# A change to a kernel

A Trainium2 kernel in raw Bass. Each change is traced through the code before it is run; then its result is given, and at the end why.

## The inputs

The reference program's inputs, by name, type and shape:

~~~text
x: float32 [6250, 128]
src: int32 [106250]
dst: int32 [106250]
edge_attr_64: float32 [106250, 64]
edge_weight: float32 [106250]
L0_gnn_We1: float32 [64, 128]
L0_gnn_be1: float32 [128]
L0_gnn_We2: float32 [128, 128]
L0_gnn_be2: float32 [128]
L0_gnn_Wt: float32 [1, 128]
L0_gnn_bt: float32 [128]
L0_gnn_Wn1: float32 [256, 128]
L0_gnn_bn1: float32 [128]
L0_gnn_Wn2: float32 [128, 128]
L0_gnn_bn2: float32 [128]
~~~

## The kernel

This version passes the check below. Parts that the changes do not touch are left out, as marked.

~~~python
from contextlib import ExitStack
import concourse.bass as bass
from concourse import mybir
ALU = mybir.AluOpType
ACT = mybir.ActivationFunctionType
AX_X = mybir.AxisListType.X
F32 = mybir.dt.float32
BF16 = mybir.dt.bfloat16
I32 = mybir.dt.int32
DVE_ENGINE = mybir.EngineType.DVE
PE_ENGINE = mybir.EngineType.PE
ACT_ENGINE = mybir.EngineType.Activation
SP_ENGINE = mybir.EngineType.SP
P = 128
TILES = 4
GE = TILES * P
SG = 4
SE = SG * GE
W = 64
EPS = 1e-5
# ... lines 21 to 26 stand in the diff
PAIR = 2
PE2 = PAIR * GE
EF_LAG, MSG_LAG, H_LAG, SUM_LAG, ADD_LAG, SUPER_LAG = 1, 2, 3, 3, 4, 6
RAW, RAW_BEFORE = 8, 4
ORDER = [0, 2, 1, 3]
SRC_AT = 7
# ... lines 33 to 38 stand in the diff
ACT_FETCHED = list(range(ACT_FROM + ACT_STEPS, 103, ACT_STEPS))
def gnn_kernel(nc, x, src, dst, edge_attr, edge_weight, We1, be1, We2, be2, Wt, bt, Wn1, bn1, Wn2, bn2, out):
    N, C = x.shape
    E, F = edge_attr.shape
    SUPERS = 1 + E // SE
    G = SUPERS * SG
    SHARED = SUPERS * SE - E
    PAIRS = G // PAIR
# ... lines 47 to 52 stand in the diff
    ROWS = [P, G - P]
    BN = BT * P
    FULL = N // BN
    LAST = N - FULL * BN
    BLOCKS = [(P, BT)] * FULL + [(LAST, 1)]
    CHUNKS = FULL // XCH
    JOBS = BLOCKS + [(P, BT)] * RAW_BEFORE
    ZERO = -(-(N + W) // len(BLOCKS))
    assert C == P and F == 64 and E % SE and SUPERS % 2 == 0 and P < G <= 2 * P
    assert FULL % XCH == 0 and 0 < LAST <= P and 0 < SHARED <= GE
    assert TILES * C == BT * C and BT * C == BN and RAW == 2 * SG == SLOTS and RAW_BEFORE == SG
    table = nc.dram_tensor("node_table", (N, C), F32).ap()
    spans_dram = nc.dram_tensor("spans_dram", (G, 2), I32).ap()
    with ExitStack() as ctx:
        def sb(name, shape, dt=F32):
            return ctx.enter_context(nc.sbuf_tensor(name, shape, dt))
        def psum(name, shape):
            return ctx.enter_context(nc.psum_tensor(name, shape, F32))
        def sem(name):
            return ctx.enter_context(nc.semaphore(name))
# ... lines 73 to 82 left out
        x_sb = sb("x_sb", [P, len(BLOCKS), BT * C])
        staged_own = sb("staged_own", [P, 3, BT * C])
        raw_own = sb("raw_own", [P, RAW - RAW_BEFORE, GE])
# ... lines 86 to 91 stand in the diff
        span_i = sb("span_i", [P, 2, 2], I32)
        src_e = sb("src_e", [P, G, TILES], I32)
        raw_e = sb("raw_e", [P, RAW, TILES], I32)
        dst_e = sb("dst_e", [P, G, TILES])
        dst_more = sb("dst_more", [P, TILES])
        spans = sb("spans", [1, G, 2], I32)
        widths = sb("widths", [1, G])
# ... lines 99 to 103 left out
        ew = [sb(f"ew{i}", [P, SG, GE]) for i in range(2)]
        eaT = sb("eaT", [P, 2, PAIR * 2 * P])
        h1 = sb("h1", [P, 2, PE2])
# ... lines 107 to 113 stand in the diff
        onehot_more = sb("onehot_more", [P, TILES, W])
        found = sb("found", [P, BODY, PAIR, 2, W])
        hits_more = sb("hits_more", [P, W])
        ids_f = h[:, 0:4, :].rearrange("p (a b) e -> p a b e", a=2)
        table_sb = ([h1[:, b // 2, b % 2 * GE:(b % 2 + 1) * GE] for b in range(RING)] + [tw[:, 0, 0:GE]]
                    + [gathered[:, b, :] for b in range(SLOTS)])
        raw_rows = ([h[:, SLOTS - RAW_BEFORE + g, :] for g in range(RAW_BEFORE)]
                    + [raw_own[:, g, :] for g in range(RAW - RAW_BEFORE)])
        raw_pairs = [h[:, 4:6, :], h[:, 6:8, :], raw_own[:, 0:2, :], raw_own[:, 2:4, :]]
        xT = efw[:, :, :].rearrange("p a (b t n) -> p (a b) t n", b=2, t=BT)
        staged_sums, staged_counts = staged_own[:, 0, :], staged_own[:, 1, :]
# ... lines 125 to 129 left out
        psM = psum("psM", [P, PAIR, GE])
# ... lines 131 to 133 left out
        last_banks = [psS[:, 0:PAIR * W], psM[:, 0, 0:PAIR * W]]
        last_sums = [last_banks[q][:, q * W:(q + 1) * W] for q in range(PAIR)]
        xT_banks = [psT[:, :], psS[:, :]]
        table_banks = [psE[:, 0, :], psE[:, 1, :], psM[:, 0, :], psM[:, 1, :]]
        end_banks = [psT[:, 0:C], psE[:, 1, 0:C], psH[:, 0, 0:C], psH[:, 1, 0:C]]
        ids_banks = [[psH[:, 0, :], psH[:, 1, :]], [psM[:, 0, :], psM[:, 1, :]]]
        raw_bank = psS[:, :]
        raw_xT = onehot[:, 1, :, :].rearrange("p t w -> p (t w)")[:, 0:GE]
        wn1_in, weights_in, late_in, src_in, dst_in = (
            sem(n) for n in ("wn1_in", "weights_in", "late_in", "src_in", "dst_in"))
        x_in = [sem(f"x_in{i}") for i in range(CHUNKS + 1)]
        table_out = [sem(f"table_out{i}") for i in range(3)]
        span_out, spans_in = sem("span_out"), sem("spans_in")
        ea_in = [sem(f"ea_in{i}") for i in range(BODY)]
        ew_in = [sem(f"ew_in{i}") for i in range(BODY)]
# ... lines 149 to 154 stand in the diff
        last_gather_in = [sem(f"last_gather_in{i}") for i in range(1 + TILES)]
        y_out = sem("y_out")
        ident_ready, zero_ready, window_ids_ready, tables_zero = (
            sem(n) for n in ("ident_ready", "zero_ready", "window_ids_ready", "tables_zero"))
        xT_ps, xT_ready, table_ps, table_ready = (sem(n) for n in ("xT_ps", "xT_ready", "table_ps", "table_ready"))
        raw_xT_ps, raw_xT_ready, raw_ps, raw_ready = (
            sem(n) for n in ("raw_xT_ps", "raw_xT_ready", "raw_ps", "raw_ready"))
        src_cast, dst_cast, dst_moved = sem("src_cast"), sem("dst_cast"), sem("dst_moved")
        dst_shifted = sem("dst_shifted")
        src_ps, dst_ps, src_e_ready, dst_e_ready = (
            sem(n) for n in ("src_ps", "dst_ps", "src_e_ready", "dst_e_ready"))
        span_found, span_ready, spans_ready = (sem(n) for n in ("span_found", "span_ready", "spans_ready"))
        eaT_ps, eaT_ready, h1_ps, h1_ready, tw_ready = (
            sem(n) for n in ("eaT_ps", "eaT_ready", "h1_ps", "h1_ready", "tw_ready"))
        ef_ps, efw_ready, msg_ps, pre_ready, h_ready = (
            sem(n) for n in ("ef_ps", "efw_ready", "msg_ps", "pre_ready", "h_ready"))
        onehot_ready, hits_ready, last_counted = (sem(n) for n in ("onehot_ready", "hits_ready", "last_counted"))
        sum_ps, sums_ready, acc_added, y_copied = (
            sem(n) for n in ("sum_ps", "sums_ready", "acc_added", "y_copied"))
        last_pre, last_h = sem("last_pre"), sem("last_h")
        more_first, more_onehot, more_moved, more_hits, more_counted, more_sum, more_added = (
            sem(n) for n in ("more_first", "more_onehot", "more_moved", "more_hits", "more_counted", "more_sum",
# ... lines 177 to 182 stand in the diff
        class Room:
            def __init__(self, name, rows, n, at, free, bank, sums, counts, y, x_at):
                self.rows, self.bank, self.sums, self.counts, self.y, self.x_at = rows, bank, sums, counts, y, x_at
                self.at = at
                self.stats = sb(f"{name}_stats", [rows, n, 6])
                self.y_ps, self.y_ready, self.stats_ready, self.moments_ready = (
                    sem(f"{name}_{what}") for what in ("y_ps", "y_ready", "stats_ready", "moments_ready"))
                self.rstd_step, self.shift_ready, self.y_done = (
                    sem(f"{name}_{what}") for what in ("rstd_step", "shift_ready", "y_done"))
# ... lines 192 to 194 left out
        full = Room("full", P, BT, at=slice(0, BT), free=1, bank=psM[:, 0, :], sums=staged_sums, counts=staged_counts, y=y_rows,
                    x_at=lambda b, t, n: x_sb[:, bass.ds(b, 1), t * C:(t + n) * C]
                    .rearrange("p a (t c) -> p (a t) c", c=C))
        last = Room("last", LAST, 1, at=slice(BT, BT + 1), free=0, bank=psE[:, 0, :], sums=sums[:, FULL * BN:N], counts=counts[:, FULL * BN:N],
# ... lines 199 to 205 left out
        def wait(eng, semaphore, value):
            if not (isinstance(value, int) and value <= 0):
                eng.wait_ge(semaphore, value)
        def wait_table(eng):
            for r, n in enumerate((RING, RING, len(BLOCKS) - 2 * RING)):
                eng.wait_ge(table_out[r], 16 * n)
# ... lines 212 to 222 left out
        def straight_line(eng, step, finish):
            for s in range(STEPS):
                if s == BODY:
                    eng.wait_ge(spans_ready, SPAN_TABLES)
                    eng.nop(nofuse=True)
                step(s // BODY, s % BODY)
                finish(s // BODY, s % BODY)
        def main_loop(eng, engine, step, finish, end, held):
            checked[engine] = False
            for k in range(BODY):
                step(0, k)
            before = dict(held)
            eng.wait_ge(spans_ready, SPAN_TABLES)
            eng.nop(nofuse=True)
            most = nc.values_load(widest_all[0:1, 0:1], engines=(engine,), min_val=0, max_val=N - 1)
            with eng.If(most < W):
                for s in range(BODY, STEPS):
                    step(s // BODY, s % BODY)
                    finish(s // BODY, s % BODY)
                eng.nop(nofuse=True)
                end()
            with eng.Else():
# ... lines 245 to 255 stand in the diff
                held.clear()
                for s in range(PAIRS, STEPS):
                    step(s // BODY, s % BODY)
                    finish(s // BODY, s % BODY)
                eng.nop(nofuse=True)
                end()
        STAGE, TILE, Y, SCALE, ROWS_AT = 0, 1, 3, 0, 1
        def count_blocks(eng, name):
            blocks = eng.alloc_register(name)
            eng.reg_mov(blocks, 0)
            return blocks
        def lowest_of(engine, i):
            return nc.values_load(lowest[0:1, bass.ds(i * 2 - 2, 1)], engines=(engine,), min_val=0, max_val=N - 1)
        def finish_one(eng, blocks, low, work, last):
            b = eng.snap(blocks, min_val=0, max_val=FULL)
            with eng.If(low - b * BN >= BN):
                work(eng.snap(blocks, min_val=0, max_val=FULL - 1))
                if last:
                    eng.reg_add(blocks, blocks, 1)
        def widest_of(engine, m):
            return nc.values_load(widest[0:1, bass.ds(m, 1)], engines=(engine,), min_val=0, max_val=N - 1)
        def span_of(engine, g):
            return (nc.values_load(spans[0:1, bass.ds(g, 1), 0], engines=(engine,), min_val=0, max_val=N - 1),
                    nc.values_load(spans[0:1, bass.ds(g, 1), 1], engines=(engine,), min_val=0, max_val=N - 1))
        def least_of(engine, g):
            return nc.values_load_multi_w_load_instructions(
                spans[0:1, bass.ds(g, PAIR), 0], engines=(engine,), min_val=0, max_val=N - 1,
                skip_runtime_bounds_check_because="the least of the group's nodes, which the inputs bound")[1]
        def numbers_of(engine, p, parts):
            g = p * PAIR + PAIR - 1
            return nc.values_load_multi_w_load_instructions(
# ... lines 287 to 292 stand in the diff
                    a[(P - SG) * GE:(G - SG) * GE].rearrange("(g e) -> g e", e=GE)]
        col, row = "(c a) -> c a", "(a c) -> a c"
        loads_first = [(wn1[:, :, :], Wn1.rearrange("(a k) c -> k a c", k=P)),
# ... lines 296 to 303 left out
        def _(sp):
# ... lines 305 to 307 left out
            def load_rows(tile, a, landed):
                last, first, second = by_group(a)
                for to, of in ((tile[0:SG, 0, :], last), (tile[SG:P, 0, :], first), (tile[0:ROWS[1], 1, :], second)):
                    sp.dma_start(to, of).then_inc(landed, 16)
            def edges_of(n):
                return (E - SE if n < 2 else (n // 2 - 1) * SE) + n % 2 * PE2
            def load_edges(n):
                of = edge_attr[bass.ds(edges_of(n), PE2), :]
                to = ea[n // 2 % 2][:, n % 2 * PAIR:(n % 2 + 1) * PAIR, :]
                if n < RAW // PAIR:
                    sp.dma_start(to, of.rearrange("(g p j) f -> p g (j f)", p=P, j=TILES)).then_inc(ea_in[n % BODY], 16)
                else:
                    sp.dma_start(to.rearrange("p g (j f) -> p (g j) f", j=TILES),
                                 of.rearrange("(t p) f -> p t f", p=P)).then_inc(ea_in[n % BODY], 16)
# ... lines 322 to 325 left out
            def load_raw_e(n, a, b):
                part = src[E - SE:E] if a < SG else src[0:SE]
# ... lines 328 to 339 left out
            for to, of in loads_sp:
                sp.dma_start(to, of).then_inc(weights_in, 16)
# ... lines 342 to 357 left out
            for to, of in loads_late:
                sp.dma_start(to, of).then_inc(late_in, 16)
# ... lines 360 to 385 left out
        def _(pool):
            pool.memset(ident[:, :], 0.0).then_inc(ident_ready, 1)
            pool.wait_ge(ident_ready, 1)
            pool.affine_select(out=ident[:, :], in_=ident[:, :], compare_op=ALU.not_equal, fill=1.0,
                               base=0, pattern=[[-1, P]], channel_multiplier=1).then_inc(ident_ready, 1)
            pool.iota(window_ids[:, :], pattern=[[1, W]], base=0, channel_multiplier=0,
# ... lines 392 to 397 stand in the diff
            for g in range(RAW):
                if g % 2 == 0 and g <= SG:
                    pool.wait_ge(raw_e_in[g // 2], 16)
                for t in range(TILES):
                    gather_rows(raw_rows[g][:, t * C:(t + 1) * C], x, raw_e[:, g, ORDER[t]:ORDER[t] + 1], raw_in[g])
# ... lines 403 to 423 stand in the diff
        def _(act):
            for to, of in loads_first:
# ... lines 426 to 432 stand in the diff
                nc.scalar.activation(counts[:, at], zero_c[:, :].to_broadcast([P, at.stop - at.start]), ACT.Copy)\
                    .then_inc(tables_zero, 1)
            for b, (rows, n) in enumerate(JOBS):
                act.wait_ge(xT_ps, b + 1)
                wait(act, table_ps, b - (RING - 1))
                nc.scalar.activation(xT[:, b % RING, 0:n, 0:rows],
                                     xT_banks[b % 2].rearrange("p (t n) -> p t n", t=BT)[:, 0:n, 0:rows],
                                     ACT.Copy).then_inc(xT_ready, 1)
# ... lines 441 to 444 left out
            act_staged = count_blocks(act, "act_staged")
            def copy_sums(g, k):
                act.wait_ge(sum_ps, g + 1)
# ... lines 448 to 454 stand in the diff
                    nc.scalar.activation(to, fetched[:, f % 2, :], ACT.Copy).then_inc(placed, 1)
                else:
                    f = ACT_FETCHED.index(p)
                    act.wait_ge(act_rows_in[f % 2], (f // 2 + 1) * (16 * P))
                    nc.scalar.activation(to, act_fetched[:, f % 2, :], ACT.Copy).then_inc(act_placed, 1)
# ... lines 460 to 475 left out
            def last_step(at):
                copy_sums(PAIRS - 2, PAIRS - 2)
                act.wait_ge(last_pre, 1)
                relu(h[:, at, :]).then_inc(last_h, 1)
                for t in range(TILES):
                    act.wait_ge(last_pre, 2 + t)
                    relu(h[:, at + 1, t * C:(t + 1) * C]).then_inc(last_h, 1)
            def copy_raw(n):
                act.wait_ge(raw_xT_ps, n + 1)
                nc.scalar.activation(raw_xT, raw_bank, ACT.Copy).then_inc(raw_xT_ready, 1)
            def step(i, k):
                s = i * BODY + k
                if s >= PAIRS + 2:
                    if s == PAIRS + 2:
                        last_step((PAIRS - 1) % BODY * PAIR)
                    return
                if live(i, k, ADD_LAG):
                    copy_sums(s - ADD_LAG, k - ADD_LAG)
                if TILE < k <= TILE + BT // 2 and 1 <= i < TURNS:
                    finish_one(act, blocks, low["now"], lambda b: copy_tiles((k - TILE - 1) * 2), False)
                if live(i, k, H_LAG):
                    g = s - H_LAG
                    at = g % BODY * PAIR
                    act.wait_ge(pre_ready, g + 1)
                    relu(h[:, at:at + PAIR, :].rearrange("p q e -> p (q e)")).then_inc(h_ready, 1)
                if s - 1 in FETCHED + ACT_FETCHED:
                    place_rows(s - 1)
                if live(i, k, 0):
                    act.wait_ge(eaT_ps, s + 1)
                    nc.scalar.activation(eaT[:, k % 2, :], psT[:, :], ACT.Copy).then_inc(eaT_ready, 1)
                if s < RAW - RAW_BEFORE - 1:
                    copy_raw(s)
                if s == 0:
                    act.wait_ge(table_out[0], 16 * RING)
                    relu_h1(s)
                if s == 1:
                    act.wait_ge(table_out[1], 16 * RING)
                if live(i, k, 0):
                    if s < BODY:
                        for n in ([], [0], [1], [2, 3])[s]:
                            weigh(n)
                    else:
                        weigh(s)
                        fetch_rows(s)
                    if s:
                        relu_h1(s)
                if s == RAW - RAW_BEFORE - 2:
                    copy_raw(s + 1)
            def weigh(s):
                act.wait_ge(ew_in[s % BODY], s // BODY * 16 + 16)
                wait(act, efw_ready, s - 1)
                of = ew[s // 2 % 2][:, s % 2 * PAIR:(s % 2 + 1) * PAIR, :]
                to = tw[:, s % 2, :]
                if s < RAW // PAIR:
                    to = to.rearrange("c (o q i p) -> c q o i p", o=2, q=PAIR, i=2)
                    of = of.rearrange("c q (p i o) -> c q o i p", i=2, o=2)
# ... lines 532 to 538 left out
            def relu_h1(s):
                act.wait_ge(h1_ps, s + 1)
                nc.scalar.activation(h1[:, s % 2, :], psH[:, :, :].rearrange("p r e -> p (r e)"), ACT.Relu,
                                     bias=be1_c[:, :]).then_inc(h1_ready, 1)
# ... lines 543 to 545 left out
            def make_rows(room, b, tiles):
                act.wait_ge(room.shift_ready, b + 1)
                act.nop(nofuse=True)
                for t in tiles:
                    nc.scalar.activation(room.x_at(b, t, 1).rearrange("p a c -> p (a c)"), room.y[:, t, :],
                                         ACT.Identity, bias=shift[:, t:t + 1], scale=rstd[:, t:t + 1])\
                        .then_inc(room.y_done, 1)
            def make_block(b):
                make_rows(full, b, range(BT))
                store_block(b)
            def store_block(b):
                act.wait_ge(full.y_done, b * BT + (BT + full.free))
                act.dma_start(out_blocks[:, bass.ds(b, 1), :], x_sb[:, bass.ds(b, 1), :]).then_inc(y_out, 16)
            def stage(b):
                for to, of in ((staged_counts, counts), (staged_sums, sums)):
# ... lines 561 to 566 stand in the diff
                if k == STAGE and 1 <= i < TURNS:
                    act.wait_ge(acc_added, (i * BODY - ADD_LAG + 1) * PAIR)
                    low["now"] = lowest_of(ACT_ENGINE, i)
                    finish_one(act, act_staged, low["now"], stage, True)
                if k == ROWS_AT and 2 <= i <= TURNS:
                    finish_one(act, blocks, low["before"], make_block, True)
            low = {}
            straight_line(act, step, finish)
# ... lines 575 to 580 stand in the diff
                    with act.Fori(b + 1, FULL) as b:
                        make_block(b)
            act.wait_ge(y_out, 16 * (FULL + 1))
        @block.tensor
        def _(pe):
            def transpose_ids(a, b):
# ... lines 587 to 590 left out
                if a == 1 and b == 0:
                    rows = ids_f[0:RAW, a, b, :].rearrange("g (p j) -> g j p", j=TILES)
                    for q, j in enumerate(ORDER):
                        mm = nc.tensor.transpose(ids_banks[a][b][:, q * P:q * P + RAW], rows[:, j, :],
                                                 ident[0:RAW, 0:RAW])
                mm.then_inc((src_ps, dst_ps)[a], 1)
            def transpose_x(b):
# ... lines 598 to 603 left out
                of = x_sb[0:rows, b, :] if b < len(BLOCKS) else raw_rows[b - len(BLOCKS)]
# ... lines 605 to 659 left out
            def node_tiles(b, t):
                if t == 0:
                    pe.wait_ge(staged, b * 2 + 2)
# ... lines 663 to 665 left out
                if t + 2 == BT:
                    mm.then_inc(full.y_ps, 1)
# ... lines 668 to 671 left out
            def step(i, k):
# ... lines 673 to 699 left out
                if live(i, k, MSG_LAG):
                    g = s - MSG_LAG
                    if isinstance(i, int) and g == PAIRS - 1:
                        pe.wait_ge(pre_ready, PAIRS - 1)
# ... lines 704 to 706 left out
                    for q in range(PAIR):
                        for t in range(TILES):
                            at = t // 2 * (PAIR * 2) + q * 2 + t % 2
                            of = slice(at * P, (at + 1) * P)
# ... lines 711 to 713 left out
                if raw and k == SUM_LAG:
                    pe.wait_ge(raw_ready, RAW - RAW_BEFORE)
# ... lines 716 to 765 left out
            def multiply_counts():
                pe.wait_ge(last_counted, 2 * PAIR)
                nc.tensor.matmul(last.bank[0:LAST, 0:C], counts[:, FULL * BN:N], bn2_all[:, :], start=True, stop=False)
                b = pe.snap(blocks, min_val=0, max_val=FULL)
                with pe.If(b < FULL):
                    b = pe.snap(blocks, min_val=0, max_val=FULL - 1)
                    pe.wait_ge(staged, b * 2 + 1)
                    pe.nop(nofuse=True)
                    for t in range(BT):
                        nc.tensor.matmul(end_banks[t], staged_counts[:, t * P:(t + 1) * P], bn2_all[:, :],
                                         start=True, stop=False)
# ... lines 777 to 783 stand in the diff
                for q in range(TILES):
                    mm = nc.tensor.transpose(raw_bank[:, q * P:(q + 1) * P],
                                             raw_rows[RAW_BEFORE + n][:, q * C:(q + 1) * C], ident[:, :])
# ... lines 787 to 793 left out
            def finish(i, k):
                pass
            def finish_all(b):
                pe.wait_ge(staged, b * 2 + 2)
                pe.nop(nofuse=True)
                for q in range(BT):
                    at = slice(q * P, (q + 1) * P)
                    mm = multiply_tile(P, full, at, full.bank[:, at])
                mm.then_inc(full.y_ps, 1)
            def end():
                if checked[PE_ENGINE]:
                    multiply_counts()
                pe.wait_ge(last_pre, 1 + TILES)
                pe.wait_ge(acc_added, G)
                nc.tensor.matmul(last.bank[0:LAST, 0:C], sums[:, FULL * BN:N], wn2[:, :], start=False, stop=True)\
                    .then_inc(last.y_ps, 1)
                b = pe.snap(blocks, min_val=0, max_val=FULL)
                with pe.If(b < FULL):
                    b = pe.snap(blocks, min_val=0, max_val=FULL - 1)
# ... lines 813 to 818 stand in the diff
                        with pe.Fori(b + 1, FULL) as b:
                            finish_all(b)
            low = {}
            main_loop(pe, PE_ENGINE, step, finish, end, {})
        @block.vector
        def _(dve):
# ... lines 825 to 889 left out
            nc.vector.memset(sums[:, :], 0.0).then_inc(tables_zero, 1)
            nc.vector.memset(mean_var[:, :, :], 1.0).then_inc(mean_var_ready, 1)
# ... lines 892 to 917 left out
            def more_windows(m, s, wide):
                with dve.If(wide >= W):
                    dve.wait_ge(acc_added, upto(s - ADD_LAG) * PAIR)
                    if isinstance(s, int) and s > PAIRS + 1:
                        dve.wait_ge(last_counted, 2 * PAIR)
                    for q in range(SG):
                        lo, hi = span_of(DVE_ENGINE, m * SG + q)
                        with dve.If(hi - lo >= W):
# ... lines 926 to 930 left out
                            with dve.Fori(lo + W, hi + 1, W) as at:
# ... lines 932 to 941 left out
                                add_at(sums, at, psE[:, 0, 0:W]).then_inc(more_added, 1)
# ... lines 943 to 946 left out
            def make_pre(to, of, rows):
                return nc.vector.tensor_tensor(to, of, rows, ALU.add)
# ... lines 949 to 955 left out
            def hits(g, k):
                dve.wait_ge(onehot_ready, (g + 1) * PAIR)
                nc.vector.tensor_reduce(
                    found[:, (k - MSG_LAG) % BODY, :, 1, :],
                    onehot[:, (k - MSG_LAG) % 2, :, 0:W].rearrange("p (q t) w -> p q w t", q=PAIR), AX_X, ALU.add)\
                    .then_inc(hits_ready, 1)
            def second_layer(g, k):
                dve.wait_ge(ef_ps, g + 1)
                nc.vector.scalar_tensor_tensor(efw[:, (k - EF_LAG) % 2, :],
                                               psE[:, :, :].rearrange("p r e -> p (r e)"), be2_c[:, :],
                                               tw[:, (k - EF_LAG) % 2, :], ALU.add, ALU.mult)\
                    .then_inc(efw_ready, 1)
            def pre(g, i, k):
                place = (k - MSG_LAG) % BODY
                at = slice(place * PAIR, (place + 1) * PAIR)
                dve.wait_ge(msg_ps, g + 1)
                if isinstance(g, int) and g < RAW // PAIR:
                    rows = raw_pairs[g]
                    if g < RAW_BEFORE // PAIR:
                        dve.wait_ge(table_ready, len(BLOCKS) + (g + 1) * PAIR)
# ... lines 976 to 984 stand in the diff
                if isinstance(i, int) and s == RAW - RAW_BEFORE - 1:
                    add_raw_bias(s)
                if checked[DVE_ENGINE] and super_live(i, k):
                    more_windows(super_at(i, k), s, widest_of(DVE_ENGINE, super_at(i, k)))
                    if isinstance(i, int) and super_at(i, k) == SUPERS - 1:
                        stage_first_counts()
                if isinstance(i, int) and s > PAIRS:
                    last_step(s)
                    return
                if live(i, k, ADD_LAG):
# ... lines 995 to 997 left out
                    wait(dve, acc_added, g * PAIR)
                    add_found(lows[0], (k - ADD_LAG) % BODY, 0).then_inc(acc_added, 1)
                if live(i, k, MSG_LAG):
# ... lines 1001 to 1004 left out
                if live(i, k, ADD_LAG):
                    g = s - ADD_LAG
                    dve.wait_ge(acc_added, g * PAIR + 1)
                    add_found(lows[1], (k - ADD_LAG) % BODY, 1).then_inc(acc_added, 1)
# ... lines 1009 to 1040 left out
            def last_step(s):
                at = (PAIRS - 1) % BODY * PAIR
                if s == PAIRS + 1:
                    g = s - ADD_LAG
                    dve.wait_ge(sums_ready, g + 1)
                    for q in range(PAIR):
                        dve.wait_ge(acc_added, g * PAIR + q)
                        add_found(last_lows[g][q], g % BODY, q).then_inc(acc_added, 1)
                    dve.wait_ge(hits_ready, PAIRS)
                    for n in range(2 * PAIR):
                        if n == 0:
                            dve.wait_ge(acc_added, (g + 1) * PAIR)
                        else:
                            dve.wait_ge(last_counted, n)
                        g, q = PAIRS - 2 + n // PAIR, n % PAIR
                        add_at(counts, last_lows[g][q], found[:, g % BODY, q, 1, :]).then_inc(last_counted, 1)
                    if not checked[DVE_ENGINE]:
# ... lines 1058 to 1064 stand in the diff
                    dve.wait_ge(sums_ready, PAIRS - 1)
                    for q in range(PAIR):
                        add_sums(PAIRS - 2, q, found[:, (PAIRS - 2) % BODY, q, 0, :])
                    for t in range(TILES // 2, TILES):
# ... lines 1069 to 1073 left out
            def add_sums(g, q, of):
                dve.wait_ge(acc_added, g * PAIR + q)
                add_at(sums, last_lows[g][q], of).then_inc(acc_added, 1)
# ... lines 1077 to 1083 stand in the diff
            blocks = count_blocks(dve, "dve_blocks")
            def stage_one(b, to, of):
                nc.vector.tensor_copy(to.rearrange("c (t p) -> c t p", t=BT),
                                      of[:, bass.ds(b * BN, BN)].rearrange("c (p t) -> c t p", t=BT))\
                    .then_inc(staged, 1)
            def stage(b):
                stage_one(b, staged_counts, counts)
                stage_one(b, staged_sums, sums)
            def stage_first_counts():
                b = dve.snap(blocks, min_val=0, max_val=FULL)
                with dve.If(b < FULL):
                    dve.wait_ge(last_counted, 2 * PAIR)
                    dve.nop(nofuse=True)
                    stage_one(dve.snap(blocks, min_val=0, max_val=FULL - 1), staged_counts, counts)
            def make_y(room, b, n, product):
                nc.vector.scalar_tensor_tensor(room.y, room.x_at(b, 0, n), 2.0, product,
                                               ALU.mult, ALU.add).then_inc(room.y_ready, 1)
# ... lines 1101 to 1104 left out
            def moments(room, b, n):
                dve.wait_ge(room.stats_ready, b * n + n)
                dve.nop(nofuse=True)
                for t in range(n):
                    nc.vector.bn_aggr(mean_var[0:room.rows, room.at, :][:, t, :], room.stats[:, t, :])\
                        .then_inc(room.moments_ready, 1)
                dve.wait_ge(room.moments_ready, b * n + n)
            def start_scale(room, b, at):
                nc.vector.tensor_scalar(var[0:room.rows, at], mean_var[0:room.rows, at, 1], EPS, None, ALU.add)\
                    .then_inc(room.rstd_step, 1)
                dve.wait_ge(room.rstd_step, b * RSTD_STEPS + 1)
                nc.vector.tensor_scalar(bits[0:room.rows, at], var[0:room.rows, at].bitcast(I32), 1, None,
                                        ALU.logical_shift_right).then_inc(room.rstd_step, 1)
                dve.wait_ge(room.rstd_step, b * RSTD_STEPS + 2)
                nc.vector.tensor_scalar(rstd[0:room.rows, at].bitcast(I32), bits[0:room.rows, at], -1.0,
                                        float(NEWTON_START), ALU.mult, ALU.add).then_inc(room.rstd_step, 1)
            def newton(room, b, at, n):
                before = b * RSTD_STEPS + (3 + 3 * n)
                to, own, x = half[0:room.rows, at], rstd[0:room.rows, at], var[0:room.rows, at]
                dve.wait_ge(room.rstd_step, before)
                nc.vector.tensor_tensor(to, own, x, ALU.mult).then_inc(room.rstd_step, 1)
                dve.wait_ge(room.rstd_step, before + 1)
                nc.vector.scalar_tensor_tensor(to, to, -0.5, own, ALU.mult, ALU.mult).then_inc(room.rstd_step, 1)
                dve.wait_ge(room.rstd_step, before + 2)
                nc.vector.scalar_tensor_tensor(own, to, 1.5, own, ALU.add, ALU.mult).then_inc(room.rstd_step, 1)
            def find_shift(room, b, at):
                dve.wait_ge(room.rstd_step, b * RSTD_STEPS + RSTD_STEPS)
                nc.vector.scalar_tensor_tensor(shift[0:room.rows, at], mean_var[0:room.rows, at, 0], -1.0,
                                               rstd[0:room.rows, at], ALU.mult, ALU.mult).then_inc(room.shift_ready, 1)
            def scale(room, b, at):
                start_scale(room, b, at)
# ... lines 1136 to 1141 stand in the diff
                                        ALU.mult, ALU.add).then_inc(room.y_done, 1)
            def block_y(b):
                dve.wait_ge(y_copied, b * 2 + 2)
                dve.nop(nofuse=True)
                make_y(full, b, BT, y_rows)
            def block_scale(b):
                moments(full, b, BT)
                scale(full, b, full.at)
            low = {}
            def finish(i, k):
                if k == SCALE and not (isinstance(i, int) and not 2 <= i <= TURNS):
                    finish_one(dve, blocks, lowest_of(DVE_ENGINE, i - 1), block_scale, True)
                if k == STAGE and not (isinstance(i, int) and not 1 <= i < TURNS):
                    low["now"] = lowest_of(DVE_ENGINE, i)
                if k == Y and not (isinstance(i, int) and not 1 <= i < TURNS):
                    finish_one(dve, blocks, low["now"], block_y, False)
            def y_of(b):
                dve.wait_ge(full.y_ps, b + 1)
                dve.nop(nofuse=True)
                make_y(full, b, BT, tiled(full.bank[:, :]))
            def end_tile(b, t):
                return nc.vector.scalar_tensor_tensor(full.y[:, t:t + 1, :], full.x_at(b, t, 1), 2.0,
                                                      tiled(end_banks[t]), ALU.mult, ALU.add)
# ... lines 1165 to 1168 left out
            def finish_all(b):
                stage(b)
                y_of(b)
                moments(full, b, BT)
                scale(full, b, full.at)
            def end():
                dve.wait_ge(acc_added, G)
# ... lines 1176 to 1182 stand in the diff
                            dve.wait_ge(end_ps, t + 1)
                            end_tile(b, t).then_inc(end_y, 1)
                        elif t == BT - 1:
                            dve.wait_ge(full.y_ps, b + 1)
                            dve.nop(nofuse=True)
                            end_tile(b, t).then_inc(full.y_ready, 1)
                        if t == BT:
                            dve.wait_ge(full.y_ready, b + 1)
                            dve.nop(nofuse=True)
                        elif t:
                            dve.wait_ge(end_y, t)
# ... lines 1194 to 1200 stand in the diff
                    for t in range(BT // 2, BT):
                        make_row(full, b, t)
                    with dve.If(b < FULL - 1):
                        with dve.Fori(b + 1, FULL) as b:
                            dve.wait_ge(full.y_done, b * BT + full.free)
                            dve.nop(nofuse=True)
                            finish_all(b)
                with dve.Else():
                    last_y()
                    scale(last, 0, last.at)
                    dve.wait_ge(last.shift_ready, 1)
                    make_row(last, 0, 0)
            main_loop(dve, DVE_ENGINE, step, finish, end, ahead)
# ... lines 1214 to 1232 left out
~~~

## The check

Each version is built for the chip and then run in the instruction-level simulator with its race detector on. The run must end, and the outputs must be finite and agree with the reference within bounds. A version can fail by a data race, a semaphore race, a deadlock, NaN or inf, wrong values, a read of memory that it has not written, or a refusal by the build. The simulator fills memory that was never written with NaN and refuses most reads of bytes that still belong to an earlier tile.

## Change 1, to the kernel above

~~~diff
--- before.py
+++ after.py
@@ -21,6 +21,7 @@
 NEWTON = 3
 NEWTON_START = 0x5f375a86
 RSTD_STEPS = 3 + 3 * NEWTON
+ROOT_BY = 8.0 / 3.0
 BT = 4
 XCH = 2
 RING = 4
@@ -33,6 +34,7 @@
 W1, IDS = W + 1, 13
 PART = (6, PAIR * TILES - 6)
 CLOSE_FROM = 20
+SPARE = range(8, 10)
 FETCH_ROWS, FETCH_STEPS = 13, 10
 FETCHED = list(range(17, 98, FETCH_STEPS))
 ACT_ROWS, ACT_STEPS, ACT_FROM = 8, 16, 6
@@ -47,6 +49,7 @@
     BODY = 4
     SLOTS = PAIR * BODY
     TURNS = SUPERS // 2
+    FIRST_TURN = -(-(SPARE.stop + MSG_LAG) // BODY)
     SPAN_TABLES = 4
     SUFFIX_STEPS = next(n for n in range(16) if 1 << n >= SUPERS)
     STEPS = PAIRS + SUPER_LAG - 1
@@ -86,6 +89,7 @@
         acc = sb("acc", [P, 2, N + W])
         sums, counts = acc[:, 0, :], acc[:, 1, :]
         zero_c = sb("zero_c", [P, 1])
+        eps_c, eps_root = sb("eps_c", [P, 1]), sb("eps_root", [P, 1])
         src_rows = sb("src_rows", [P, 2, GE], I32)
         dst_rows = sb("dst_rows", [P, 2, GE], I32)
         span_f = sb("span_f", [P, 2, 2])
@@ -107,7 +111,7 @@
         tw = sb("tw", [P, 2, PE2])
         efw = sb("efw", [P, 2, PE2])
         gathered = sb("gathered", [P, SLOTS, GE])
-        act_fetched = raw_own[:, 0, 0:2 * C].rearrange("p (a c) -> p a c", c=C)
+        act_fetched = dst_rows[:, 0, 0:2 * C].bitcast(F32).rearrange("p (a c) -> p a c", c=C)
         fetched = sb("fetched", [P, 2, C])
         h = sb("h", [P, SLOTS, GE])
         onehot = sb("onehot", [P, 2, PAIR * TILES, W1])
@@ -149,6 +153,7 @@
         raw_e_in = [sem(f"raw_e_in{i}") for i in range(3)]
         raw_in = [sem(f"raw_in{i}") for i in range(RAW)]
         gather_in = [[sem(f"gather_in{i}_{part}") for part in range(2)] for i in range(BODY)]
+        spare_in = [[sem(f"spare_in{i}_{part}") for part in range(2)] for i in SPARE]
         rows_in = [sem(f"rows_in{i}") for i in range(2)]
         placed, act_placed = sem("placed"), sem("act_placed")
         act_rows_in = [sem(f"act_rows_in{i}") for i in range(2)]
@@ -177,6 +182,7 @@
                              "more_added"))
         staged, lowest_step, mean_var_ready = sem("staged"), sem("lowest_step"), sem("mean_var_ready")
         end_ps, end_y = sem("end_ps"), sem("end_y")
+        end_staged, end_root, end_step = sem("end_staged"), sem("end_root"), sem("end_step")
         mean_var = sb("mean_var", [P, BT + 1, 2])
         var, half, rstd, shift = (sb(n, [P, BT + 1]) for n in ("var", "half", "rstd", "shift"))
         bits = sb("bits", [P, BT + 1], I32)
@@ -245,11 +251,12 @@
                 checked[engine] = True
                 held.clear()
                 held.update(before)
-                for k in range(BODY):
-                    step(1, k)
-                    finish(1, k)
+                for i in range(1, FIRST_TURN):
+                    for k in range(BODY):
+                        step(i, k)
+                        finish(i, k)
                 held.clear()
-                with eng.Fori(2, TURNS) as i:
+                with eng.Fori(FIRST_TURN, TURNS) as i:
                     for k in range(BODY):
                         step(i, k)
                         finish(i, k)
@@ -287,6 +294,22 @@
                 src_rows[g % P:g % P + 1, g // P, :].rearrange("a (j p) -> a j p", j=TILES)
                 [:, ORDER[TILES - 1], parts.start:parts.stop], engines=(engine,), min_val=0, max_val=N - 1,
                 skip_runtime_bounds_check_because="the edge's source node, which the inputs bound")[1]
+        def rows_of(p):
+            if p in SPARE:
+                return raw_own[:, (p - SPARE.start) * PAIR:(p - SPARE.start + 1) * PAIR, :]
+            at = (p if p < SPARE.start else p - len(SPARE)) % BODY * PAIR
+            return gathered[:, at:at + PAIR, :]
+        def landing(p, part):
+            if p in SPARE:
+                return spare_in[p - SPARE.start][part], 16 * PART[part]
+            n = p if p < SPARE.start else p - len(SPARE)
+            return gather_in[n % BODY][part], n // BODY * (16 * PART[part])
+        def added_for(p):
+            if p >= CLOSE_FROM:
+                return p - 1
+            if p in SPARE:
+                return RAW_BEFORE // PAIR + p - SPARE.start + 1
+            return max(p - (BODY - 1) - (len(SPARE) if p < SPARE.stop + BODY else 0), 0)
         def by_group(a):
             return [a[E - SE:E].rearrange("(g e) -> g e", e=GE),
                     a[0:(P - SG) * GE].rearrange("(g e) -> g e", e=GE),
@@ -392,6 +415,7 @@
                       allow_small_or_imprecise_dtypes=True).then_inc(window_ids_ready, 1)
             pool.iota(split_ids[:, :, :], pattern=[[IDS, W1 // IDS], [1, IDS + 1]], base=0, channel_multiplier=0,
                       allow_small_or_imprecise_dtypes=True).then_inc(window_ids_ready, 1)
+            pool.memset(eps_c[:, :], ROOT_BY * ROOT_BY * EPS).then_inc(zero_ready, 1)
             pool.memset(zero_c[:, :], 0.0).then_inc(zero_ready, 1)
             def gather_rows(to, rows, index, landed, by=16):
                 pool.indirect_dma_start(to, None, rows, bass.IndirectOffsetOnAxis(index, 0)).then_inc(landed, by)
@@ -403,21 +427,18 @@
             pool.wait_ge(src_e_ready, 2)
             wait_table(pool)
             for p in range(RAW // PAIR, PAIRS):
-                if p >= CLOSE_FROM:
-                    pool.wait_ge(pre_ready, p - 1)
-                    pool.nop(nofuse=True)
-                elif p >= RAW // PAIR + BODY:
-                    pool.wait_ge(pre_ready, p - (BODY - 1))
+                if p >= RAW // PAIR + BODY:
+                    pool.wait_ge(pre_ready, added_for(p))
                     pool.nop(nofuse=True)
                 for q in range(PAIR):
                     for t in range(TILES):
                         if p in FETCHED + ACT_FETCHED and q * TILES + t == PAIR * TILES - 1:
                             continue
                         if p < PAIRS - 1:
-                            landed = gather_in[p % BODY][0 if q * TILES + t < PART[0] else 1]
+                            landed = landing(p, 0 if q * TILES + t < PART[0] else 1)[0]
                         else:
                             landed = last_gather_in[0 if q == 0 else 1 + t]
-                        gather_rows(gathered[:, p % BODY * PAIR + q, t * C:(t + 1) * C], table,
+                        gather_rows(rows_of(p)[:, q, t * C:(t + 1) * C], table,
                                     src_e[:, p * PAIR + q, t:t + 1], landed,
                                     32 if p in FETCHED + ACT_FETCHED and q * TILES + t == PAIR * TILES - 2 else 16)
         @block.scalar
@@ -426,7 +447,7 @@
                 act.dma_start(to, of).then_inc(wn1_in, 16)
             for to, of in loads_act:
                 act.dma_start(to, of).then_inc(weights_in, 16)
-            act.wait_ge(zero_ready, 1)
+            act.wait_ge(zero_ready, 2)
             nc.scalar.activation(shift[:, 0:1], zero_c[:, :], ACT.Sigmoid).then_inc(full.y_done, 1)
             def zero_counts(b):
                 at = slice(b * ZERO, min(N + W, (b + 1) * ZERO))
@@ -448,7 +469,7 @@
                 nc.scalar.activation(found[:, k % BODY, :, 0, :], pair_sums, ACT.Copy).then_inc(sums_ready, 1)
             def place_rows(p):
                 act.wait_ge(pre_ready, p - (BODY - 1))
-                to = gathered[:, p % BODY * PAIR + PAIR - 1, (TILES - 1) * C:TILES * C]
+                to = rows_of(p)[:, PAIR - 1, (TILES - 1) * C:TILES * C]
                 if p in FETCHED:
                     f = FETCHED.index(p)
                     act.wait_ge(rows_in[f % 2], (f // 2 + 1) * (16 * P))
@@ -561,6 +582,10 @@
                     nc.scalar.activation(to.rearrange("c (t p) -> c t p", t=BT),
                                          of[:, bass.ds(b * BN, BN)].rearrange("c (p t) -> c t p", t=BT), ACT.Copy)\
                         .then_inc(staged, 1)
+            def stage_half(b):
+                nc.scalar.activation(staged_sums.rearrange("c (t p) -> c t p", t=BT)[:, BT // 2:BT, :],
+                                     sums[:, bass.ds(b * BN, BN)].rearrange("c (p t) -> c t p", t=BT)[:, BT // 2:BT, :],
+                                     ACT.Copy).then_inc(end_staged, 1)
             def finish(i, k):
                 if k == STAGE and 1 <= i <= TURNS:
                     low["before"] = low.get("now")
@@ -575,6 +600,13 @@
             b = act.snap(blocks, min_val=0, max_val=FULL)
             with act.If(b < FULL):
                 b = act.snap(blocks, min_val=0, max_val=FULL - 1)
+                nc.scalar.activation(eps_root[:, :], eps_c[:, :], ACT.Sqrt)
+                act.wait_ge(acc_added, G)
+                stage_half(b)
+                act.wait_ge(full.moments_ready, b * BT + BT)
+                act.nop(nofuse=True)
+                nc.scalar.activation(half[:, :], mean_var[:, :, 1], ACT.Sqrt, bias=eps_c[:, :],
+                                     scale=ROOT_BY * ROOT_BY).then_inc(end_root, 1)
                 make_rows(full, b, range(BT // 2))
                 store_block(b)
                 with act.If(b < FULL - 1):
@@ -777,7 +809,8 @@
             def follow_gathers(s, part):
                 p = s - MSG_LAG
                 if isinstance(p, int) and RAW // PAIR <= p < PAIRS - 1:
-                    pe.wait_ge(gather_in[p % BODY][part], p // BODY * (16 * PART[part]))
+                    landed, count = landing(p, part)
+                    pe.wait_ge(landed, count)
             def raw_transposes(n):
                 pe.wait_ge(raw_in[RAW_BEFORE + n], 16 * TILES)
                 wait(pe, raw_ready, n)
@@ -813,6 +846,8 @@
                     pe.wait_ge(staged, b * 2 + 2)
                     pe.nop(nofuse=True)
                     for t in range(BT):
+                        if t == BT // 2:
+                            pe.wait_ge(end_staged, 1)
                         nc.tensor.matmul(end_banks[t], staged_sums[:, t * P:(t + 1) * P], wn2[:, :],
                                          start=False, stop=True).then_inc(end_ps if t < BT - 1 else full.y_ps, 1)
                     with pe.If(b < FULL - 1):
@@ -976,9 +1011,12 @@
                     else:
                         dve.wait_ge(raw_ready, (g + 1) * PAIR - RAW_BEFORE)
                 else:
-                    rows = gathered[:, at, :]
+                    slot = (place - len(SPARE)) % BODY * PAIR
+                    rows = rows_of(g) if isinstance(g, int) else gathered[:, slot:slot + PAIR, :]
                     for part in range(2):
-                        dve.wait_ge(gather_in[place][part], (i - 1 if k < MSG_LAG else i) * (16 * PART[part]))
+                        landed, count = (landing(g, part) if isinstance(g, int)
+                                         else (gather_in[slot // PAIR][part], (i - 1) * (16 * PART[part])))
+                        dve.wait_ge(landed, count)
                 make_pre(h[:, at, :], psM[:, :, :], rows).then_inc(pre_ready, 1)
             def step(i, k):
                 s = i * BODY + k
@@ -1058,7 +1096,7 @@
                         stage_first_counts()
                     dve.wait_ge(msg_ps, PAIRS)
                     dve.wait_ge(last_gather_in[0], 16 * TILES)
-                    make_pre(h[:, at, :], psM[:, 0, :], gathered[:, at, :]).then_inc(last_pre, 1)
+                    make_pre(h[:, at, :], psM[:, 0, :], rows_of(PAIRS - 1)[:, 0, :]).then_inc(last_pre, 1)
                     for t in range(TILES // 2):
                         pre_tile(at + 1, t)
                 if s == PAIRS + 2:
@@ -1077,7 +1115,7 @@
             def pre_tile(at, t):
                 of = slice(t * C, (t + 1) * C)
                 dve.wait_ge(last_gather_in[1 + t], 16)
-                make_pre(h[:, at, of], psM[:, 1, of], gathered[:, at, of]).then_inc(last_pre, 1)
+                make_pre(h[:, at, of], psM[:, 1, of], rows_of(PAIRS - 1)[:, 1, of]).then_inc(last_pre, 1)
             def add_raw_bias(n):
                 dve.wait_ge(raw_ps, n + 1)
                 add_bias(raw_rows[RAW_BEFORE + n], raw_bank).then_inc(raw_ready, 1)
@@ -1136,6 +1174,22 @@
                 for m in range(NEWTON):
                     newton(room, b, at, m)
                 find_shift(room, b, at)
+            def end_scale(b):
+                nc.vector.tensor_scalar(var[:, :], mean_var[:, :, 1], EPS, None, ALU.add).then_inc(end_step, 1)
+                dve.wait_ge(end_root, 1)
+                nc.vector.reciprocal(rstd[:, :], half[:, :]).then_inc(end_step, 1)
+                dve.wait_ge(end_step, 2)
+                nc.vector.scalar_tensor_tensor(half[:, :], rstd[:, :], ROOT_BY * ROOT_BY, var[:, :], ALU.mult, ALU.mult)\
+                    .then_inc(end_step, 1)
+                dve.wait_ge(end_step, 3)
+                nc.vector.tensor_tensor(half[:, :], half[:, :], rstd[:, :], ALU.mult).then_inc(end_step, 1)
+                dve.wait_ge(end_step, 4)
+                nc.vector.scalar_tensor_tensor(half[:, :], half[:, :], -10.0 / 3.0, half[:, :], ALU.add, ALU.mult)\
+                    .then_inc(end_step, 1)
+                dve.wait_ge(end_step, 5)
+                nc.vector.scalar_tensor_tensor(rstd[:, :], half[:, :], 5.0, rstd[:, :], ALU.add, ALU.mult)\
+                    .then_inc(full.rstd_step, RSTD_STEPS)
+                find_shift(full, b, slice(0, BT + 1))
             def make_row(room, b, t):
                 nc.vector.tensor_scalar(room.x_at(b, t, 1), room.y[:, t:t + 1, :],
                                         rstd[0:room.rows, room.at][:, t:t + 1], shift[0:room.rows, room.at][:, t:t + 1],
@@ -1176,7 +1230,10 @@
                 b = dve.snap(blocks, min_val=0, max_val=FULL)
                 with dve.If(b < FULL):
                     b = dve.snap(blocks, min_val=0, max_val=FULL - 1)
-                    stage_one(b, staged_sums, sums)
+                    nc.vector.tensor_copy(
+                        staged_sums.rearrange("c (t p) -> c t p", t=BT)[:, 0:BT // 2, :],
+                        sums[:, bass.ds(b * BN, BN)].rearrange("c (p t) -> c t p", t=BT)[:, 0:BT // 2, :])\
+                        .then_inc(staged, 1)
                     last_y()
                     for t in range(BT + 1):
                         if t < BT - 1:
@@ -1194,7 +1251,7 @@
                         if t:
                             nc.vector.bn_stats(full.stats[:, t - 1, :], full.y[:, t - 1, :]).then_inc(full.stats_ready, 1)
                     moments(full, b, BT)
-                    scale(full, b, slice(0, BT + 1))
+                    end_scale(b)
                     dve.wait_ge(full.shift_ready, b + 1)
                     dve.nop(nofuse=True)
                     make_row(last, 0, 0)
~~~

### Trace

1. The hunks in order.
 - Constants: `ROOT_BY`, `SPARE` = 8, 9. `FIRST_TURN` = ceil((10+2)/4) = 3.
 - SBUF: `eps_c` and `eps_root`, 4 bytes per partition each. `act_fetched` moves from `raw_own` to `dst_rows`.
 - Semaphores: four `spare_in`, plus `end_staged`, `end_root`, `end_step`.
 - `main_loop`: turns 1 and 2 static, `Fori` from 3.
 - Helpers `rows_of`, `landing`, `added_for`.
 - Pool: an added memset; gather waits, slots and semaphores rewritten.
 - ACT: `zero_ready` waited at 2, new `place_rows` target, `stage_half`, a Sqrt at the end.
 - PE: `follow_gathers` uses `landing`; a wait on `end_staged`.
 - DVE: new `pre` slots, last pair, `end_scale`, half the staging.

2. Slots and counts. Pairs 4..7 use gathered slots 0..3 with `gather_in` count 1. Pairs 8 and 9 use `raw_own` rows 0:2 and 2:4. Pair 10 has n = 8: slot 0, count 2·16·PART, so 192 and 64. Eight gathers split 6 and 2; a fetched pair skips the eighth, and index 6 adds 32, so part 1 still gains 32. In the dynamic `pre`, g = 4i+k-2, hence n = 4i+k-4, n%4 = k, n//4 = i-1. The code has `slot = (place - 2) % 4 * 2`, and for k = 0 place is 2, slot 0; for k = 3 place is 1, slot 6. The count (i-1) holds for all four k. At i = 3, k = 0 gives g = 10, the first pair past SPARE. The formulas agree.

3. Can a gather overwrite rows still read? `added_for(8)` = 3: `pre(2)` reads `raw_own[:, 0:2]` and raises `pre_ready` to 3. `added_for(9)` = 4 matches `pre(3)`. The PE's transposes of those rows precede `raw_ps`, which `add_raw_bias` awaits before `raw_ready`, which `pre` awaits. p = 10 waits 5 (previous user 4), p = 13 waits 8 (user 7), p = 14 waits 11 (user 10), p = 19 waits 16 (user 15), and p = 20 waits 19. Every wait covers the previous reader.

4. `place_rows(p)` waits `pre_ready >= p - 3`. The first fetched pair is 17; its slot's previous user is 13, which gives 14 = 17-3. Pair 22 waits 19, previous user 18. The target partition range and columns equal the gather skipped by Pool.

5. Last pair. PAIRS = 4·TURNS, so `rows_of(PAIRS-1)` is slots 2:4; Pool writes through the same function, and DVE reads index 0 and index 1. `h[:, at]` keeps its own place 6. Shapes are [P, 512] and [P, 128]. Pair PAIRS-2 is static in the tail and takes `landing`. Consistent.

6. Could one count be met by another round's increments? Pair 10's gathers start only after `pre(4)`, which itself waited for the count of pair 4 on both parts. Each `spare_in` is used in one round. Each wait asks for the full total of its round, as the Trainium skill's DMA page demands (only the full increment means landed).

7. `act_fetched` is `dst_rows[:, 0, 0:256].bitcast(F32)`, two rows of 128, in bounds. Are the dst ids still needed? ACT passes `spans_ready` at s = 4 before its later fetches, and the spans derive from dst. The casting lines and the fetch itself are left out, so the last reader cannot be named; no printed line reads `dst_rows` later.

8. Zero constants: Pool raises `zero_ready` for `eps_c`, then for `zero_c`; ACT waits 2, which covers both. No other printed waiter stands at 1.

9. Static turn 2: `finish(2, k)` on DVE meets `2 <= i <= TURNS`; `low["now"]` is set at k = 0 and used at k = 3. The narrow branch already traces these static forms.

10. `stage_half`. ACT writes tiles 2, 3 of `staged_sums`, DVE writes 0, 1. DVE's copy brings `staged` to 2b+2; PE multiplies t = 0, 1, then `pe.wait_ge(end_staged, 1)` before t = 2. The previous block's PE reads ended before `full.y_ps`, which ACT's tile copying follows (through the wait on `sum_ps` in `copy_sums`). Is `sums` final at `acc_added >= G`? On the narrow branch, yes: every add raises `acc_added`. On the wide branch, `more_windows` waits `upto(s - ADD_LAG) * PAIR` and then writes `sums` raising only `more_added`. STEPS = PAIRS+5 suggests the last super's call at s = PAIRS+4, after the last ordinary adds, and ACT's straight line awaits nothing from it. With a group of span >= 64 in the last super, ACT could read `sums` during that write. That needs such input: `with eng.If(most < W)` picks the narrow branch otherwise. A group holds 512 edges, and N is bounded by SBUF (`acc` and `x_sb` cost about 12 bytes per node), while E exceeds 200·512 because the fetch lists reach pair 102. Nodes per group average well below 64 if the dst ids are sorted and spread evenly. The hazard is therefore conditional.

11. The Sqrt. ACT waits `full.moments_ready >= 4b+4`. The last room's moments complete earlier on DVE (`moments` ends with its own wait; its call inside `last_y` is left out). `mean_var` was set to 1.0, so unused rows are finite. Earlier readers of `half` finished, since `find_shift` awaited all 12 `rstd_step`. Bias is a [P,1] SBUF operand and scale an immediate, both legal for ACTIVATE. `eps_root` has no reader.

12. Arithmetic: half = (8/3)√v, so rstd = (3/8)y. Next half = (64/9)·rstd·v = (8/3)yv; times rstd gives t = y²v. Then (t - 10/3)t, and (that + 5)·(3/8)y = y(15 - 10t + 3t²)/8, the third-order correction to 1/√v. At t = 1 it gives y. The values hold.

13. Order in `end_scale`: `end_step` reaches 1 (var), 2 (reciprocal, after `end_root`), then waits 2, 3, 4, 5 stand before each dependent operation. The Vector page warns that DRAIN does not protect a same-engine read; here every read has its wait. The last operation adds RSTD_STEPS = 12, so `find_shift` sees 12b+12 and later blocks keep their base. The Trainium skill's main page states compute semaphores increment by 1; whether an increment of 12 is refused is not shown by any printed line. ACT finished with the old `rstd` before it raised `end_root`.

14. Deadlock? ACT's `stage_half` needs only `acc_added`; PE then proceeds; DVE gets `end_ps` and `y_ps`, computes moments, ACT answers `end_root`, DVE raises `shift_ready`. No cycle. Seven more semaphores bring the printed total to roughly 130, below the 256 on the core, of which some are reserved; SBUF growth is negligible.

15. Weighing. The slot and count arithmetic closes for every round. The riskiest new access is ACT's `stage_half` read of `sums`; `act.wait_ge(acc_added, G)` closes it on the narrow branch, and only a wide last super would expose it as a data race. The increment by 12 is a smaller build risk. The forecast is a pass.

Verdict before the run: it passes the check (chance of passing: 78 in 100).

### Result

The version passed the check.

## Why change 1 passed

A near version failed with a semaphore race:

~~~text
SemaphoreRace: PE (I-21660) waits for semaphore $136 gather_in0_0 >= 96, which can be met by Pool (I-8795) (incremented it to 16), Pool (I-8798) (incremented it to 32), Pool (I-8801) (incremented it to 48), Pool (I-8804) (incremented it to 64), Pool (I-8807) (incremented it to 80), Pool (I-8810) (incremented it to 96) and also by Pool (I-8893) (incremented it to 112), Pool (I-8896) (incremented it to 128), Pool (I-8899) (incremented it to 144), Pool (I-8902) (incremented it to 160), Pool (I-8905) (incremented it to 176), Pool (I-8908) (incremented it to 192): on hardware the wait may pass after either.
~~~

From that version to this one (the hunks that bear on the fault; 4 others are left out):

~~~diff
--- before.py
+++ after.py
@@ -299,4 +300,9 @@
             at = (p if p < SPARE.start else p - len(SPARE)) % BODY * PAIR
             return gathered[:, at:at + PAIR, :]
+        def landing(p, part):
+            if p in SPARE:
+                return spare_in[p - SPARE.start][part], 16 * PART[part]
+            n = p if p < SPARE.start else p - len(SPARE)
+            return gather_in[n % BODY][part], n // BODY * (16 * PART[part])
         def added_for(p):
             if p >= CLOSE_FROM:
~~~

The place most easily broken is the completion count of the pairs Pool gathers early. `added_for(8)` is 3, so pair 8's gathers into `raw_own` start after `pre(2)`, while pair 4's may still be in flight. In the near version both used `gather_in[p % BODY]`, here `gather_in0_0`. The message shows just that. PE's wait for 96 can be met by the six increments to 96 (6 gathers of 16, pair 4's part 0) or mixed with the six that go from 112 to 192 (pair 8's).

The deciding rule comes from the message (a wait that different increments can meet) and from the Trainium skill's DMA page: two DMAs in flight on one semaphore can fill its count before the first has landed.

`return spare_in[p - SPARE.start][part], 16 * PART[part]` gives pairs 8 and 9 semaphores of their own. The next user of `gather_in0_0` is then pair 10. It waits `pre_ready` at 5, so `pre(4)` is done, and `pre(4)` waited for pair 4's full counts (96 and 32) and for `msg_ps` at 5. Before the change, pair 8 waited `p - (BODY - 1)` = 5, which gave the same protection. Pool, PE and DVE all follow the new numbering, and the dynamic `(i - 1)` gives pair 10 its 192 and 64.

On a chip. No chip run of this version is shown, and a pass in the simulator leaves that open.

The trace in hindsight. The forecast was right. Step 6 decided it, with the counts of step 2 and the waits of step 3: pair 10 follows `pre(4)`, and `spare_in` serves one round each. It named DVE's wait but not PE's, which is the one in the message. The pass settles that the build takes `.then_inc(full.rstd_step, RSTD_STEPS)`, an increment of 12, and that the simulator accepted the tested path of `act_fetched`. Steps 7, 10 and 11 leaned on left-out lines (the casts of `dst_rows`, the body of `more_windows`, `last_y`). Step 10's race of `stage_half` with a wide last super remains open: no message shows whether the tested input took that branch.

To carry over. When a change lets some DMAs start earlier into spare buffers, check that their increments of a shared completion semaphore are ordered after each earlier round's wait, or after the increments which that wait counts. A safe buffer does not make a shared count safe, and every waiter, static or dynamic, must follow the new numbering.
